# A change to a kernel

A Trainium2 kernel in raw Bass. Each change is traced through the code before it is run; then its result is given, and at the end why.

## The inputs

The reference program's inputs, by name, type and shape:

~~~text
L0_attn_a_x: float32 [2, 1024, 128]
L0_attn_a_w_qkv: float32 [384, 128]
L0_attn_a_w_proj: float32 [128, 128]
L0_attn_a_b_proj: float32 [128]
L0_attn_a_lambda_q1: float32 [4]
L0_attn_a_lambda_k1: float32 [4]
L0_attn_a_lambda_q2: float32 [4]
L0_attn_a_lambda_k2: float32 [4]
L0_attn_a_sub_norm_w: float32 [8]
L0_attn_b_Wq: float32 [128, 128]
L0_attn_b_Wk: float32 [128, 128]
L0_attn_b_Wv: float32 [128, 128]
L0_attn_b_Wo: float32 [128, 128]
L0_attn_b_bo: float32 [128]
L0_ffn_centroids: float32 [64, 128]
L0_ffn_expert_biases: float32 [64]
L0_ffn_Ws_up: float32 [128, 64]
L0_ffn_Ws_down: float32 [64, 128]
L0_ffn_W_up: float32 [64, 128, 64]
L0_ffn_W_down: float32 [64, 64, 128]
~~~

## The kernel

This version passes the check below. Parts that the changes do not touch are left out, as marked.

~~~python
from contextlib import ExitStack
import numpy as np
import concourse.bass as bass
from concourse import mybir
F32 = mybir.dt.float32
F32R = mybir.dt.float32r
BF16 = mybir.dt.bfloat16
ALU = mybir.AluOpType
ACT = mybir.ActivationFunctionType
AX_X = mybir.AxisListType.X
P = 128
BATCH, SEQ, DIM = 2, 1024, 128
NT = BATCH * SEQ // P
TB = SEQ // P
TOK = BATCH * SEQ
BANK = 512
NCH = TOK // BANK
SHIFTS = 4 * BANK // P
# ... lines 19 to 22 left out
R = 4
GPB = SUBS // R
NG = BATCH * GPB
# ... lines 26 to 53 left out
PAIRS = E // 2
FULL = PAIRS // 2
WIDES = FULL + 1
LAG = 4
FPLACES = 4
HPLACES = LAG + 1
ZSLOTS = 3
# ... lines 61 to 71 left out
ITEM = max_pass_items()
def max_slots():
# ... lines 74 to 76 left out
    before = [max((m for m in range(max(0, it - 3), it) if start[m] == start[it]), default=None) for it in range(len(ITEM))]
    return start, before
# ... lines 79 to 81 left out
def score_tiles():
    tiles = {}
    for g in range(-LEAD, NQ + 4):
        for p in range(R):
            if 0 <= g < NQ:
                tiles["score", g, p] = len(tiles)
            if p == 1 and output_at(g) is not None:
                tiles["out", output_at(g)] = len(tiles)
            if p == 1 and shift_at(g) is not None:
                tiles["shift", shift_at(g)] = len(tiles)
    return tiles
TILE = score_tiles()
# ... lines 94 to 104 left out
UP_PARTS = 2 * UP_PIECES
D_ITEM = ring_order([("qk", j, c) for c in range(NCH) for j in range(2)])
SIDE = {
    NQ - 11: [("heads_T", 0)], NQ - 10: [("proj", 0), ("stats", ("f", 0))], NQ - 9: [("norm", ("f", 0))],
    NQ - 7: [("x_T", ("f", 0))], NQ - 6: [("affinity", 0)], NQ - 5: [("top", 0)], NQ - 4: [("sum", 0)], NQ - 2: [("gate_T", 0)],
    (0, 2): [("heads_T", 1)], (0, 4): [("proj", 1), ("stats", ("f", 1))], (0, 6): [("norm", ("f", 1))],
    (0, 8): [("x_T", ("f", 1))], (0, 9): [("affinity", 1)], (0, 10): [("top", 1)], (0, 12): [("sum", 1)],
    (0, 14): [("heads", 1)], (0, 15): [("gate_T", 1)],
# ... lines 113 to 124 stand in the diff
for n, b in ((2, 0), (4, 1)):
    c, f = 2 * b + 1, 2 * b + NCH
    also((n, 5), ("y_T", n - 1), ("stats", ("b", c)))
    also((n, 7), ("norm", ("b", c)))
    also((n, 9), ("x_T", ("b", c)))
    also((n, 10), ("gram", b))
    also((n, 11), ("gram_k", b))
    also((n, 12), ("q_k", b))
    also((n, 13), ("energy", b))
    also((n, 14), ("soft_exp", b), ("soft_mix", b))
    also((n, 15), ("mix_T", b))
    also((n, 16), ("v_mix", b))
    also((n + 1, 0), ("v_all", 2 * b), ("v_all", 2 * b + 1), ("mix_out", b))
# ... lines 138 to 159 stand in the diff
    n, w = divmod(g, WIDES)
    return n * FULL + min(w, FULL)
def is_full(g):
    return g % WIDES < FULL
DVE_SIDE = ("proj", "stats", "norm", "y_T", "out_b", "top", "sum")
POOL_SIDE = ("stats", "x_T", "affinity", "top", "sum", "heads")
POOL_BUSY = 6
def works(where, stages):
    return any(st[0] in stages for st in SIDE.get(where, ()))
def low_on_pool(g):
    here = divmod(g + 1, WIDES)
    if not POOL_BUSY <= g < 2 * NCH * WIDES - 5:
        return False
    if works(here, POOL_SIDE) or works(here, ("norm",)) or works(divmod(g + 2, WIDES), ("norm",)):
        return False
    return (works(here, DVE_SIDE) or here[1] % 3 == 0)
# ... lines 176 to 182 stand in the diff
TAIL_SIDE = [st for st, late in SIDE_ITEMS if not late]
TAIL_ITEMS = sum(not late for _, late in SIDE_ITEMS)
FREED_DVE = ring_order([st for st, late in SIDE_ITEMS if st[0] in BY_DVE or not late])
FREED_ACT = ring_order([st for st, late in SIDE_ITEMS if st[0] in BY_ACT and late])
SIDE_ORDER = [st for st, _ in SIDE_ITEMS]
LN = ring_order([("a", c) for c in range(NCH)] + [st[1] for k in SIDE_STEPS for st in SIDE[k] if st[0] == "stats"])
TAIL_BANK, DOWN_BANK, SIDE_BANK = 1, 6, 7
def score_banks():
    wide, bank = TILE["score", NQ - LEAD + 1, 0], []
    for n in range(len(TILE)):
        bank.append(4 + n % 3 if n < wide else 3 if n == wide else bank[n - 4])
    bank[TILE["out", 2 * NG - 1]] = DOWN_BANK
    before = [max((m for m in range(max(0, n - 8), n) if bank[m] == bank[n]), default=None) for n in range(len(TILE))]
    return bank, before
SCORE_BANK, TILE_BEFORE = score_banks()
def side_bank(item):
    return TAIL_BANK if SIDE_ITEM[item] < TAIL_ITEMS else SIDE_BANK
# ... lines 200 to 205 stand in the diff
                 w_q, w_k, w_v, w_o, b_o, cent, e_bias, ws_up, ws_down, w_up, w_down, out):
    ctx = ExitStack()
    with ctx:
        used = {}
        def sb(name, shape, dt=F32, where=ctx):
            used[where] = used.get(where, 0) + int(np.prod(shape[1:])) * (2 if dt == BF16 else 4)
            return where.enter_context(nc.sbuf_tensor(name, shape, dt))
        def sem(name):
            return ctx.enter_context(nc.semaphore(name))
        X = sb("X", [P, NT, DIM])
        XC = sb("XC", [P, NT, DIM])
        SQ = sb("SQ", [P, NT, DIM])
        XT = sb("XT", [P, TOK])
# ... lines 219 to 223 left out
        WSUL = sb("WSUL", [P, P], F32R); WSDL = sb("WSDL", [P, DIM], F32R)
        WUH = sb("WUH", [P, E * F], F32R); WDH = sb("WDH", [P, PAIRS * DIM], F32R)
        WSUH = sb("WSUH", [P, P], F32R); WSDH = sb("WSDH", [P, DIM], F32R)
        ident = sb("ident", [P, P]); identb = sb("identb", [P, P], BF16)
# ... lines 228 to 242 left out
        O = XT[:].rearrange("p (g t v) -> p g t v", g=NG, t=TB)
# ... lines 244 to 247 left out
        PARTS = sb("PARTS", [P, BATCH, 3, 2, SEQ], BF16, where=prep)
# ... lines 249 to 252 left out
        PR = sb("PR", [P, PRING, R, BANK], where=attn)
# ... lines 254 to 256 left out
        OTS = sb("OTS", [P, 2, BANK], where=attn)
# ... lines 258 to 261 left out
        KA = sb("KA", [P, 2, R // 2, BANK], BF16, where=attn)
        NEGMAX = sb("NEGMAX", [P, 2, SHIFTS], where=attn); SHR = sb("SHR", [P, SHIFTS], where=attn)
# ... lines 264 to 266 left out
        HF = sb("HF", [P, FPLACES, 2, BANK])
        HH = sb("HH", [P, HPLACES, 2, BANK], F32R); HL = sb("HL", [P, HPLACES, 2, BANK], F32R)
        YS = sb("YS", [P, BANK])
# ... lines 270 to 277 left out
        XH = sb("XH", [P, TOK], F32R); XL = sb("XL", [P, TOK], F32R)
        CWT = sb("CWT", [E, BANK]); GATE = sb("GATE", [P, GSLOTS, 2, BANK])
# ... lines 280 to 283 left out
        PS = ctx.enter_context(nc.psum_tensor("PS", [P, 8, BANK], F32))
        q_stack = nc.dram_tensor("q_stack", (NG, R, HD_A, SLOTS, SEQ), BF16, kind="Internal").ap()
        k_stack = nc.dram_tensor("k_stack", (NG, R, HD_A, SLOTS, SEQ), BF16, kind="Internal").ap()
        gate_d = nc.dram_tensor("gate_d", (2 * NCH, E, BANK), F32, kind="Internal").ap()
        mixed_d = nc.dram_tensor("mixed_d", (BATCH, S0, HD_B, HEADS_B, S1), F32, kind="Internal").ap()
# ... lines 289 to 298 left out
        st_w = [sem(f"st_w{b}") for b in range(BATCH)]
# ... lines 300 to 309 left out
        side_full, side_act, side_dve = sem("side_full"), sem("side_act"), sem("side_dve")
# ... lines 311 to 313 left out
        xh_ok, xl_ok = sem("xh_ok"), sem("xl_ok")
# ... lines 315 to 318 left out
        hh_ok, hl_ok, hl_pool, down_ok = sem("hh_ok"), sem("hl_ok"), sem("hl_pool"), sem("down_ok")
        y_evac = sem("y_evac")
        blk_ok, en_in, en_exp, mix_in = (sem(n) for n in ("blk_ok", "en_in", "en_exp", "mix_in"))
        mix_w = [sem(f"mix_w{b}") for b in range(BATCH)]
        mix_r = [sem(f"mix_r{b}") for b in range(BATCH)]
        stored = sem("stored")
        def evacuated(item):
            if item in FREED_DVE:
                return side_dve, FREED_DVE[item] + 1
            return side_act, FREED_ACT[item] + 1
        def part_of(part, j, c):
            return PARTS[:, c // 2, part, j, c % 2 * BANK:(c % 2 + 1) * BANK]
# ... lines 331 to 343 left out
        def _(sp):
            x_rows = x.rearrange("b (n p) c -> p (b n) c", p=P)
            def load_x(c):
                sp.dma_start(X[:, 4 * c:4 * c + 4, :], x_rows[:, 4 * c:4 * c + 4, :]).then_inc(ld_x[c], 16)
# ... lines 348 to 363 left out
            for part, made in enumerate((qk_hi, qk_mid)):
                for j in range(2):
                    sp.wait_ge(made, 2 * NCH // BATCH - 1 + j)
# ... lines 367 to 378 left out
            def load_max(u, g):
                for rp in range(R // 2):
                    if g == 0 and rp:
                        sp.wait_ge(qa_ld[0], MAX_LOADS // 2)
                    for h in range(2):
                        strips = slice(2 * STRIP * h, 2 * STRIP * (h + 1))
                        sp.dma_start(QA[strips, u, rp, :],
                                     q_stack[g, 2 * rp:2 * rp + 2].rearrange("r d c n -> (r d c) n")).then_inc(qa_ld[u], 16)
                        sp.dma_start(KA[strips, u, rp, :],
                                     k_stack[g, 2 * rp:2 * rp + 2, :, :, h * BANK:(h + 1) * BANK].rearrange("r d c n -> (r d c) n")
# ... lines 389 to 391 left out
            def load_up(part):
                es = slice(part * E // UP_PARTS, (part + 1) * E // UP_PARTS)
                sp.dma_start(RAWU[:].rearrange("d (e f) -> d e f", f=F)[:, es, :],
                             w_up[es, :, :].rearrange("e d f -> d e f")).then_inc(ld_up, 16)
            def shift_rows(s, half):
# ... lines 397 to 400 left out
                sp.dma_start(QB[SHIFT_SLOT:P:SLOTS, u, half * BANK:(half + 1) * BANK], SHT[:, half, :]).then_inc(sh_r, 16)
# ... lines 402 to 416 left out
                        sp.wait_ge(st_w[1], STACK_WRITES)
                if more:
                    sp.wait_ge(m_full, ITEM["max", QPG * s + QPG - 1, 1] + 1)
                    load_max(u, s + 2)
                if s < UP_PIECES:
                    for half in range(2):
                        load_up(2 * s + half)
# ... lines 424 to 432 stand in the diff
            write_gates(0)
            for n in range(2 * NCH):
                sp.wait_ge(gate_w, 16 * (n + 1))
                gates = gate_d[n].rearrange("(w u h) t -> w h u t", u=2, h=2)
                for w in range(FULL):
                    k = n * FULL + w
                    if k >= GSLOTS:
                        sp.wait_ge(hf_ok, k - GSLOTS + 1)
                    for h in range(2):
# ... lines 442 to 452 stand in the diff
            def link(ins):
                nsteps[0] += 1
                ins.then_inc(pool_step, 1)
                pool.wait_ge(pool_step, nsteps[0])
            link(nc.gpsimd.memset(ident[:], 0.0))
            nc.gpsimd.affine_select(out=ident[:], in_=ident[:], compare_op=ALU.not_equal, fill=1.0, base=0,
                                    pattern=[[-1, P]], channel_multiplier=1).then_inc(ident_ok, 1)
            pool.wait_ge(ident_ok, 1)
            nc.gpsimd.tensor_copy(identb[:], ident[:]).then_inc(identb_ok, 1)
# ... lines 462 to 467 left out
            def newton(r, t, v, done):
                link(nc.gpsimd.tensor_tensor(t, r, r, op=ALU.mult))
                link(nc.gpsimd.tensor_tensor(t, t, v, op=ALU.mult))
                link(nc.gpsimd.tensor_scalar(t, t, -0.5, 1.5, ALU.mult, ALU.add))
# ... lines 472 to 491 left out
            def split_up(k):
                cols = slice(k * BANK, (k + 1) * BANK)
                pool.wait_ge(ld_up, 16 * UP_PARTS // UP_PIECES * (k + 1))
                link(nc.gpsimd.tensor_tensor(WUH[:, cols], RAWU[:, cols], ZERO[:, 0:1].to_broadcast([P, BANK]), op=ALU.add))
                nc.gpsimd.tensor_tensor(WUL[:, cols], RAWU[:, cols], WUH[:, cols].bitcast(F32), op=ALU.subtract).then_inc(w_lo, 1)
# ... lines 497 to 501 left out
            def shift_parts(hs):
                pool.wait_ge(m_free, ITEM["max", TB * hs + TB - 1, 1] + 1)
                u = hs % 2
                top, rest = (t.rearrange("p (r t) -> p r t", r=R) for t in (NEGMAX[:, u, :], SHR[:]))
                nc.gpsimd.tensor_tensor(SHP[:, u, :, 0, :], top, ZERO[:].rearrange("p (r t) -> p r t", r=R), op=ALU.add).then_inc(sh_split, 1)
                pool.wait_ge(sh_split, (4 * hs + 1))
                nc.gpsimd.tensor_tensor(rest, top, SHP[:, u, :, 0, :], op=ALU.subtract).then_inc(sh_split, 1)
                pool.wait_ge(sh_split, (4 * hs + 2))
                nc.gpsimd.tensor_tensor(SHP[:, u, :, 1, :], rest, ZERO[:].rearrange("p (r t) -> p r t", r=R), op=ALU.add).then_inc(sh_split, 1)
# ... lines 511 to 521 left out
            link(nc.gpsimd.tensor_tensor(lam_p[:, :, 0:2], lam_p[:, :, 0:2], lam_p[:, :, 2:4], op=ALU.add))
            nc.gpsimd.tensor_tensor(lam_s[:], lam_p[:, :, 0], lam_p[:, :, 1], op=ALU.add).then_inc(lam_in, 1)
# ... lines 524 to 527 left out
            for n, (dst, src, hi) in enumerate(((WSUL, RAWSU, WSUH), (WSDL, RAWSD, WSDH))):
# ... lines 529 to 531 left out
            link(nc.gpsimd.tensor_scalar(neg_lam[:], neg_lam[:], -LAMBDA_INIT, None, ALU.add))
            def output(k):
# ... lines 534 to 540 left out
                nc.gpsimd.tensor_scalar(ORT[:], ORT[:], -1.0, 2.0, ALU.mult, ALU.add).then_inc(o_step, 1)
# ... lines 542 to 549 left out
                nc.gpsimd.tensor_tensor(O[:, k // 2, 4 * (k % 2):4 * (k % 2) + 4, :].rearrange("p t (h v) -> p (t h) v", v=VD),
                                        tm[:, :, 0, :], tm[:, :, 1, :], op=ALU.add).then_inc(o_done, 1)
            def heads_norm(k):
# ... lines 553 to 555 left out
                link(nc.gpsimd.tensor_tensor(rms_q[:, :, 0:4], rms_q[:, :, 0:4], rms_q[:, :, 4:8], op=ALU.add))
                link(nc.gpsimd.tensor_tensor(rms_q[:, :, 0:2], rms_q[:, :, 0:2], rms_q[:, :, 2:4], op=ALU.add))
                link(nc.gpsimd.tensor_tensor(rms_v[:], rms_q[:, :, 0], rms_q[:, :, 1], op=ALU.add))
                link(nc.gpsimd.tensor_scalar(rms_v[:], rms_v[:], 1.0 / VD, EPS_A, ALU.mult, ALU.add))
# ... lines 560 to 562 left out
                link(nc.gpsimd.tensor_scalar(rms_t[:], rms_t[:], -0.5, 1.5, ALU.mult, ALU.add))
# ... lines 564 to 572 left out
            for hs in range(1, 2 * NG):
# ... lines 574 to 581 left out
                if hs == 3:
                    pool.wait_ge(ln_xn, NCH)
                    nc.gpsimd.tensor_tensor(X[:], X[:], BPROJ[:].unsqueeze(1).to_broadcast([P, NT, DIM]), op=ALU.add).then_inc(xb_ok, 1)
# ... lines 585 to 588 left out
            def side(where):
                for stage, arg in SIDE.get(where, ()):
                    if stage == "heads":
                        heads(arg)
                    elif stage == "x_T" and arg[0] == "f":
                        cols = slice(chunk_of(arg) * BANK, (chunk_of(arg) + 1) * BANK)
                        pool.wait_ge(xh_ok, arg[1] + 1)
                        nc.gpsimd.tensor_tensor(XL[:, cols], XT[:, cols], XH[:, cols].bitcast(F32), op=ALU.subtract).then_inc(xl_ok, 1)
                    elif stage == "stats":
                        root_of(arg)
                    elif stage == "affinity":
                        pool.wait_ge(*evacuated(("affinity", arg)))
                        nc.gpsimd.tensor_tensor(BI, AFF, EBIAS[:].unsqueeze(1).to_broadcast([P, 4, E]), op=ALU.add).then_inc(bi_ok, 1)
                    elif stage == "top":
# ... lines 603 to 605 left out
                    elif stage == "sum":
                        pool.wait_ge(wrec_ok, arg + 1)
                        if arg:
                            pool.wait_ge(*evacuated(("gate_T", arg - 1)))
                        nc.gpsimd.tensor_tensor(CH, EX, wrec[:].unsqueeze(2).to_broadcast([P, 4, E]), op=ALU.mult).then_inc(ch_ok, 1)
                    elif stage == "x_T":
                        tiles = X[:, 4 * arg[1]:4 * arg[1] + 4, :]
                        pool.wait_ge(ln_xn, LN[arg] + 1)
                        nc.gpsimd.tensor_tensor(tiles, tiles, BO[:].unsqueeze(1).to_broadcast([P, 4, DIM]), op=ALU.add).then_inc(x_biased, 1)
            def low(g):
                pool.wait_ge(hh_ok, g + 1)
                if g >= HPLACES:
                    pool.wait_ge(down_ok, g - HPLACES + 1)
                k, f, u = g % HPLACES, g % FPLACES, 2 if is_full(g) else 1
                nc.gpsimd.tensor_tensor(HL[:, k, 0:u, :], HF[:, f, 0:u, :], HH[:, k, 0:u, :].bitcast(F32),
# ... lines 621 to 629 left out
            for g in range(2 * NCH * WIDES):
                n, w = divmod(g, WIDES)
# ... lines 632 to 636 left out
            if low_on_pool(2 * NCH * WIDES - 1):
                low(2 * NCH * WIDES - 1)
        @block.scalar
        def _(act):
            def evac(key, dst, src):
                n = A_ITEM[key]
                act.wait_ge(a_full, n + 1)
                nc.scalar.activation(dst, src(a_bank(n)), ACT.Copy).then_inc(a_free, 1)
            def transposed(c):
                evac(("xT", c), XT[:, c * BANK:(c + 1) * BANK], lambda n: PS[:, n, :])
# ... lines 647 to 650 left out
            def high_part(j, c):
                n = D_ITEM["qk", j, c]
                act.wait_ge(d_full, n + 1)
                nc.scalar.activation(part_of(0, j, c), PS[:, 4 + n % 4, :], ACT.Copy).then_inc(qk_hi, 1)
            def middle_part(j, c):
                n = D_ITEM["qk", j, c]
                act.wait_ge(qk_r1, n + 1)
                nc.scalar.activation(part_of(1, j, c), R1[:, n % 4, :], ACT.Copy).then_inc(qk_mid, 1)
# ... lines 659 to 661 left out
            def centroids():
                n = A_ITEM["centT"]
                act.wait_ge(a_full, n + 1)
                nc.scalar.activation(CT[:], PS[:, a_bank(n), 0:E], ACT.Copy)
                nc.scalar.activation(WVT[:], PS[:, a_bank(n), E:E + DIM], ACT.Copy).then_inc(a_free, 1)
# ... lines 667 to 692 left out
            nc.scalar.activation(WDH[:], RAWD[:], ACT.Copy).then_inc(w_hi, 1)
# ... lines 694 to 707 left out
            for dst, src in ((WSUH, RAWSU), (WSDH, RAWSD)):
                nc.scalar.activation(dst[:], src[:], ACT.Copy).then_inc(w_hi, 1)
            act.wait_ge(first_ld, FIRST_LOADS)
            act.wait_ge(st_w[0], STACK_WRITES)
            def exp_quad(s):
# ... lines 713 to 716 left out
                for p, r in enumerate(SCORE_ORDER):
# ... lines 718 to 722 left out
                    if p == 1 and output_at(s) is not None and output_at(s) < DVE_OUT:
                        copy_out(output_at(s))
            def evac_out(k):
# ... lines 726 to 728 left out
                nc.scalar.activation(OTS[:, k % 2, :], PS[:, 7, :], ACT.Copy).then_inc(o_evac, 1)
            def copy_out(k):
# ... lines 731 to 734 left out
                nc.scalar.activation(OSB[:, k % 2, :, :], PS[:, SCORE_BANK[n], :].rearrange("p (m v) -> p m v", v=STRIP)[:, :, 0:VD + 1],
                                     ACT.Copy).then_inc(out_ok, 1)
            def side_evac(item, dst, src, func=ACT.Copy):
                act.wait_ge(side_full, SIDE_ITEM[item] + 1)
                nc.scalar.activation(dst, src, func).then_inc(side_act, 1)
            def side(where, routing=False, mid=False):
                for item in SIDE.get(where, ()) if routing else side_work(where, mid):
                    stage, arg = item
                    bank = side_bank(item) if item in SIDE_ITEM else None
                    if routing and (stage != "affinity" or item in TAIL_SIDE):
                        continue
                    if item in TAIL_SIDE:
                        if stage == "affinity":
                            act.wait_ge(*evacuated(item))
                            nc.scalar.activation(EX, AFF, ACT.Exp, scale=-1.0).then_inc(ex_ok, 1)
                    elif stage == "heads_T":
                        side_evac(item, XT[:, arg * BANK:(arg + 1) * BANK], PS[:, bank, :])
                    elif stage == "x_T":
                        cols = slice(chunk_of(arg) * BANK, (chunk_of(arg) + 1) * BANK)
# ... lines 754 to 766 stand in the diff
                            continue
                        act.wait_ge(*evacuated(item))
                        act.wait_ge(ch_ok, arg)
                        nc.scalar.activation(EX, AFF, ACT.Sigmoid).then_inc(ex_ok, 1)
                    elif stage == "gate_T":
                        act.wait_ge(gate_w, 16 * arg)
                        side_evac(item, CWT[:], PS[0:E, bank, :])
# ... lines 774 to 776 left out
                    elif stage == "mix_T":
                        side_evac(item, MIX[:], PS[:, bank, 0:DIM])
                    elif stage == "v_all":
# ... lines 780 to 782 left out
                        side_evac(item, VP[:, :, h * (S1 // 2):(h + 1) * (S1 // 2)],
                                  PS[:, bank, :].rearrange("p (j i) -> p i j", i=S0))
                    elif stage == "mix_out":
                        act.wait_ge(*evacuated(("v_all", 2 * arg + 1)))
                        act.dma_start(mixed_d[arg].rearrange("i d a j -> (d a) i j"), VP[:]).then_inc(mix_w[arg], 16)
                    elif stage == "mix_back":
                        act.wait_ge(mix_w[arg], 16)
                        if arg:
                            act.wait_ge(*evacuated(("out_b", 1)))
                        act.dma_start(RT[:], mixed_d[arg].rearrange("i d a j -> (i d) (a j)")).then_inc(mix_r[arg], 16)
            def high(g):
                if g >= HPLACES:
                    act.wait_ge(down_ok, g - HPLACES + 1)
# ... lines 796 to 799 left out
                k, f, u = g % HPLACES, g % FPLACES, 2 if is_full(g) else 1
                nc.scalar.activation(HH[:, k, 0:u, :], HF[:, f, 0:u, :], ACT.Copy).then_inc(hh_ok, 1)
            def silu(g):
                act.wait_ge(z_full, g + 1)
                z = 2 * (g % ZSLOTS)
                if is_full(g):
                    nc.scalar.activation(PS[:, z:z + 2, :], PS[:, z:z + 2, :], ACT.Silu).then_inc(silu_ok, 1)
                    return
                if g >= FPLACES:
                    act.wait_ge(hh_ok, g - FPLACES + 1)
# ... lines 810 to 818 stand in the diff
            silu(0)
            silu(1)
            for g in range(2 * NCH * WIDES):
                n, w = divmod(g, WIDES)
                side((n, w))
                if g > 1:
                    silu(g)
                if n and w == LAG - 1:
                    chunk_sum(n - 1)
                side((n, w), mid=True)
                if g:
# ... lines 830 to 836 stand in the diff
            nsteps = [0]
            def link(ins):
                nsteps[0] += 1
                ins.then_inc(dve_step, 1)
                dve.wait_ge(dve_step, nsteps[0])
            def stats(key):
                n, c = LN[key], chunk_of(key)
                for t in range(4):
                    last = nc.vector.bn_stats(ln_st[:, n % 2, t, :], X[:, 4 * c + t, :])
# ... lines 846 to 849 left out
                nc.vector.tensor_scalar(ln_ve[:, n % 2, :], ln_mv[:, n % 2, :, 1], LN_EPS, None, ALU.add).then_inc(ln_var, 1)
            def norm(key):
                n, c = LN[key], chunk_of(key)
                dve.wait_ge(ln_r_ok, n + 1)
                for t in range(4):
                    last = nc.vector.tensor_scalar(XC[:, 4 * c + t, :], X[:, 4 * c + t, :], ln_mv[:, n % 2, t, 0:1],
# ... lines 856 to 874 left out
            for c in range(NCH):
                dve.wait_ge(ld_x[c], 16)
                stats(("a", c))
                if 1 <= c <= 2:
                    norm(("a", c - 1))
            rest(0, 0)
            norm(("a", 2))
# ... lines 882 to 886 left out
            norm(("a", 3))
            dve.wait_ge(ident_ok, 1)
            link(nc.vector.tensor_reduce(T8[:], ident[:].rearrange("p (a d) -> p d a", d=HD_B), axis=AX_X, op=ALU.add))
            link(nc.vector.tensor_reduce(H16[:], ident[:].rearrange("p (a d) -> p a d", d=HD_B), axis=AX_X, op=ALU.add))
# ... lines 891 to 895 left out
            def max_quad(s):
                for key in quad_items(s):
                    if key[2] == 0 and shift_at(s) is not None:
# ... lines 899 to 910 left out
                if not quad_items(s) and shift_at(s) is not None:
# ... lines 912 to 930 left out
            def gated(g):
# ... lines 932 to 934 left out
                if g >= FPLACES:
                    dve.wait_ge(hh_ok, g - FPLACES + 1)
                    dve.wait_ge(hl_ok, lows_before(g - FPLACES + 1, False))
                    dve.wait_ge(hl_pool, lows_before(g - FPLACES + 1, True))
                nc.vector.tensor_tensor(HF[:, k, :, :], PS[:, z:z + 2, :], GATE[:, h % GSLOTS, :, :], op=ALU.mult).then_inc(hf_ok, 1)
            def low(g):
                if g >= HPLACES:
                    dve.wait_ge(down_ok, g - HPLACES + 1)
                dve.wait_ge(hh_ok, g + 1)
                k, f, u = g % HPLACES, g % FPLACES, 2 if is_full(g) else 1
                nc.vector.tensor_tensor(HL[:, k, 0:u, :], HF[:, f, 0:u, :], HH[:, k, 0:u, :].bitcast(F32),
                                        op=ALU.subtract).then_inc(hl_ok, 1)
            def side(where):
                for item in SIDE.get(where, ()):
                    stage, arg = item
                    bank = side_bank(item) if item in SIDE_ITEM else None
                    if item in FREED_DVE:
                        dve.wait_ge(side_full, SIDE_ITEM[item] + 1)
                    if item in TAIL_SIDE and stage == "heads_T":
                        nc.vector.tensor_copy(XT[:, arg * BANK:(arg + 1) * BANK], PS[:, bank, :]).then_inc(side_dve, 1)
                    elif item in TAIL_SIDE and stage == "x_T":
                        cols = slice(chunk_of(arg) * BANK, (chunk_of(arg) + 1) * BANK)
                        nc.vector.tensor_copy(XT[:, cols], PS[:, bank, :])
                        nc.vector.tensor_copy(XH[:, cols], PS[:, bank, :]).then_inc(xh_ok, 1)
                        dve.wait_ge(xh_ok, arg[1] + 1)
                        dve.sem_inc(side_dve, 1)
                    elif item in TAIL_SIDE and stage == "affinity":
                        nc.vector.tensor_copy(AFF, PS[:, bank, 0:4 * E].rearrange("p (t e) -> p t e", e=E)).then_inc(side_dve, 1)
                    elif item in TAIL_SIDE and stage == "gate_T":
                        nc.vector.tensor_copy(CWT[:], PS[0:E, bank, :]).then_inc(side_dve, 1)
                    elif stage in ("proj", "out_b"):
                        tiles = X[:, 4 * arg:4 * arg + 4, :].rearrange("p t c -> p (t c)")
                        if stage == "proj":
                            dve.wait_ge(xb_ok, 1)
# ... lines 969 to 977 stand in the diff
                        dve.wait_ge(*evacuated(before))
                        stats(arg)
                    elif stage == "norm":
                        norm(arg)
                    elif stage == "top":
                        if isinstance(where, int):
                            dve.wait_ge(ex_ok, arg + 1)
                            link(nc.vector.tensor_scalar(EX, EX, 1.0, None, ALU.add))
# ... lines 986 to 994 left out
                    elif stage == "sum":
                        dve.wait_ge(picked, arg + 1)
                        link(nc.vector.tensor_reduce(wsum[:], EX, axis=AX_X, op=ALU.add))
                        link(nc.vector.tensor_scalar(wsum[:], wsum[:], 1e-8, None, ALU.add))
                        nc.vector.reciprocal(wrec[:], wsum[:]).then_inc(wrec_ok, 1)
                    elif stage == "gram":
                        nc.vector.tensor_copy(GRAM[:], PS[:, bank, 0:DIM]).then_inc(side_dve, 1)
                    elif stage == "gram_k":
                        nc.vector.tensor_copy(GK[:], PS[:, bank, 0:DIM]).then_inc(side_dve, 1)
                    elif stage == "q_k":
# ... lines 1005 to 1007 left out
                        nc.vector.tensor_reduce(QKR[:], QK[:].rearrange(by_head, d=HD_B), axis=AX_X, op=ALU.add).then_inc(side_dve, 1)
                    elif stage == "energy":
                        link(nc.vector.tensor_reduce(en_m[:], PS[:, bank, 0:HEADS_B], axis=AX_X, op=ALU.max))
                        nc.vector.tensor_scalar(EN[:], PS[:, bank, 0:HEADS_B], en_m[:], None, ALU.subtract).then_inc(side_dve, 1)
                        dve.wait_ge(*evacuated(item))
                        dve.sem_inc(en_in, 1)
                    elif stage == "soft_mix":
                        dve.wait_ge(en_exp, arg + 1)
                        link(nc.vector.tensor_reduce(en_s[:], EN[:], axis=AX_X, op=ALU.add))
# ... lines 1017 to 1021 left out
                    elif stage == "v_mix":
                        nc.vector.tensor_copy(VMIX[:].rearrange("p (d a) -> p a d", a=HEADS_B),
                                              PS[:, bank, 0:DIM].rearrange("p (a d) -> p a d", d=HD_B)).then_inc(side_dve, 1)
# ... lines 1025 to 1033 left out
            for g in range(2 * NCH * WIDES):
                n, w = divmod(g, WIDES)
# ... lines 1036 to 1040 left out
            if not low_on_pool(2 * NCH * WIDES - 1):
                low(2 * NCH * WIDES - 1)
            side((2 * NCH, 0))
        @block.tensor
        def _(pe):
            mm = nc.tensor.matmul
            def ring(key, items, full, free, put):
# ... lines 1048 to 1050 left out
                put(a_bank(n) if items is A_ITEM else 4 + n % 4).then_inc(full, 1)
            def transposes(tiles):
                def put(n):
                    for j, t in enumerate(tiles):
                        last = nc.tensor.transpose(PS[:, n, j * P:j * P + t.shape[0]], t, ident[0:t.shape[0], 0:t.shape[0]])
                    return last
                return put
            def warm(times):
                for _ in range(times):
                    mm(PS[:, 7, :], identb[:], ONES[:, 0:BANK], start=True, stop=True)
# ... lines 1061 to 1066 left out
            def chunk(w, c):
                return lambda n: mm(PS[:, n, :], w, XT[:, c * BANK:(c + 1) * BANK], start=True, stop=True)
# ... lines 1069 to 1082 left out
            def values(c):
# ... lines 1084 to 1088 left out
                tokens(XT, WT[:, 2, :], c)(a_bank(n)).then_inc(a_full, 1)
            def centroids():
# ... lines 1091 to 1093 left out
                nc.tensor.transpose(PS[:, a_bank(n), 0:E], CENT[:], ident[0:E, 0:E])
                nc.tensor.transpose(PS[:, a_bank(n), E:E + DIM], WB[:, 2, :], ident[:]).then_inc(a_full, 1)
# ... lines 1096 to 1117 left out
            def m_items(which):
                for key in which:
                    it = ITEM[key]
                    e = MAX_SLOT[it]
                    if MAX_BEFORE[it] is not None:
# ... lines 1123 to 1127 left out
                    if hs == 0:
                        strip = slice(STRIP * r, STRIP * (r + 1))
                        for h in range(2):
                            last = mm(PS[:, e + h, :], QB[strip, 0, nt * P:(nt + 1) * P],
                                      KB[strip, 0, h * BANK:(h + 1) * BANK], start=True, stop=True)
# ... lines 1133 to 1152 left out
            def bank_free(n):
                before = TILE_BEFORE[n]
                if before is not None:
                    kind, *at = TILE_NAME[before]
# ... lines 1157 to 1164 left out
            def scores(s, p):
# ... lines 1166 to 1175 left out
                strip = slice(STRIP * r, STRIP * (r + 1))
                mm(PS[:, SCORE_BANK[n], :], KB[strip, u, mt * P:(mt + 1) * P],
                   QB[strip, u, half * BANK:(half + 1) * BANK], start=True, stop=True).then_inc(s_full, 1)
            def out_tile(k):
# ... lines 1180 to 1182 left out
                for j in range(4):
                    last = nc.tensor.transpose(PS[:, SCORE_BANK[n], j * P:(j + 1) * P], OTS[:, k % 2, j * P:(j + 1) * P], ident[:])
                last.then_inc(s_full, 1)
            def weighted_values(s, h):
# ... lines 1187 to 1196 left out
                cols = slice(h * BANK // 2, (h + 1) * BANK // 2) if mt else slice(0, BANK)
                for r in range(R):
                    last = mm(PS[STRIP * r:STRIP * (r + 1), 7, cols], VG[:, u, mt, r // 2, :], PR[:, s % PRING, r, cols],
# ... lines 1200 to 1202 left out
            def quad(s):
# ... lines 1204 to 1210 left out
                if output_at(s) is not None:
                    out_tile(output_at(s))
                if shift_at(s) is not None:
# ... lines 1214 to 1221 left out
                if s >= NQ - BODY + HEAD_Q:
                    side(s)
                if valued:
                    weighted_values(s - 1, 1)
            def side(where, mid=False):
                for item in side_work(where, mid):
                    stage, arg = item
                    bank = side_bank(item) if item in SIDE_ITEM else None
# ... lines 1230 to 1236 stand in the diff
                    if stage == "heads_T":
                        pe.wait_ge(heads_ok, arg // 2 + 1)
                        last = transposes([XC[:, 4 * arg + j, :] for j in range(4)])(bank)
                    elif stage == "proj":
                        pe.wait_ge(*evacuated(("heads_T", arg)))
                        last = tokens(XT, WT[:, 3, :], arg)(bank)
                    elif stage == "x_T":
                        c = chunk_of(arg)
                        pe.wait_ge(ln_xn, LN[arg] + 1)
                        last = transposes([XC[:, 4 * c + j, :] for j in range(4)])(bank)
                    elif stage == "affinity":
                        pe.wait_ge(*evacuated(("x_T", ("f", arg))))
                        for j in range(4):
                            t = 4 * (arg % NCH) + j
                            last = mm(PS[:, bank, j * E:(j + 1) * E], XT[:, t * P:(t + 1) * P], CT[:], start=True, stop=True)
                    elif stage == "gate_T":
# ... lines 1253 to 1261 stand in the diff
                            last = mm(PS[:, bank, 0:DIM], t, t, start=j == 0, stop=j == TB - 1)
                    elif stage == "gram_k":
                        pe.wait_ge(*evacuated(("gram", arg)))
                        last = mm(PS[:, bank, 0:DIM], GRAM[:], WB[:, 1, :], start=True, stop=True)
                    elif stage == "q_k":
                        pe.wait_ge(*evacuated(("gram_k", arg)))
                        last = mm(PS[:, bank, 0:DIM], WB[:, 0, :], GK[:], start=True, stop=True)
                    elif stage == "energy":
                        pe.wait_ge(blk_ok, 1)
                        pe.wait_ge(*evacuated(("q_k", arg)))
                        last = mm(PS[:, bank, 0:HEADS_B], BLK[:], QKR[:], start=True, stop=True)
                    elif stage == "mix_T":
                        pe.wait_ge(mix_in, arg + 1)
                        last = nc.tensor.transpose(PS[:, bank, 0:DIM], MIXT[:], ident[:])
                    elif stage == "v_mix":
                        pe.wait_ge(*evacuated(("mix_T", arg)))
                        last = mm(PS[:, bank, 0:DIM], WVT[:], MIX[:], start=True, stop=True)
                    elif stage == "v_all":
                        pe.wait_ge(*evacuated(("v_mix", arg // 2)))
                        pe.wait_ge(*evacuated(("x_T", ("b", arg))))
                        last = chunk(VMIX[:], arg)(bank)
                    elif stage == "out_b":
# ... lines 1284 to 1289 stand in the diff
                return mm(dst, al, bh, start=False, stop=last)
            def up(g):
                n, w = divmod(g, WIDES)
                cols = slice(n % NCH * BANK, (n % NCH + 1) * BANK)
                if g >= ZSLOTS:
                    before = g - ZSLOTS
                    if is_full(before):
                        pe.wait_ge(hf_ok, full_before(before) + 1)
                    else:
                        pe.wait_ge(silu_ok, before + 1)
                for u in range(2 if w < FULL else 1):
                    j = 2 * w + u
                    wh, wl = (WUH[:, j * P:(j + 1) * P], WUL[:, j * P:(j + 1) * P]) if w < FULL else (WSUH[:], WSUL[:])
                    last = split3(PS[:, 2 * (g % ZSLOTS) + u, :], wh, wl, XH[:, cols], XL[:, cols], True, True)
                last.then_inc(z_full, 1)
            def down(g):
                n, w = divmod(g, WIDES)
                k = g % HPLACES
                if w == 0 and n:
                    pe.wait_ge(y_evac, n)
                pe.wait_ge(hh_ok, g + 1)
                if low_on_pool(g):
                    pe.wait_ge(hl_pool, lows_before(g + 1, True))
                else:
                    pe.wait_ge(hl_ok, lows_before(g + 1, False))
                for u in range(2 if w < FULL else 1):
                    j = 2 * w + u
                    wh, wl = (WDH[:, j * DIM:(j + 1) * DIM], WDL[:, j * DIM:(j + 1) * DIM]) if w < FULL else (WSDH[:], WSDL[:])
                    last = split3(PS[:, DOWN_BANK, :], wh, wl, HH[:, k, u, :], HL[:, k, u, :], j == 0, w == FULL)
                last.then_inc(down_ok, 1)
# ... lines 1320 to 1325 left out
            pe.wait_ge(*evacuated(("gate_T", 0)))
# ... lines 1327 to 1331 left out
            for g in range(2 * NCH * WIDES):
                n, w = divmod(g, WIDES)
                if g == LAG:
                    pe.wait_ge(out_ok, 2 * NG)
                side((n, w))
                if w == 0 and n:
                    pe.wait_ge(xl_ok, n + 1)
                if g > 1:
                    up(g)
# ... lines 1341 to 1348 stand in the diff
        "L0_attn_b_Wq", "L0_attn_b_Wk", "L0_attn_b_Wv", "L0_attn_b_Wo", "L0_attn_b_bo", "L0_ffn_centroids",
        "L0_ffn_expert_biases", "L0_ffn_Ws_up", "L0_ffn_Ws_down", "L0_ffn_W_up", "L0_ffn_W_down"]
_OUTS = [((BATCH, SEQ, DIM), "float32")]
def kernel(**inputs):
    import numpy as _np
    import concourse.bacc as _bacc
    from concourse import mybir as _mybir
# ... lines 1356 to 1368 left out
~~~

## The check

Each version is built for the chip and then run in the instruction-level simulator with its race detector on. The run must end, and the outputs must be finite and agree with the reference within bounds. A version can fail by a data race, a semaphore race, a deadlock, NaN or inf, wrong values, a read of memory that it has not written, or a refusal by the build. The simulator fills memory that was never written with NaN and refuses most reads of bytes that still belong to an earlier tile.

## Change 1, to the kernel above

~~~diff
--- before.py
+++ after.py
@@ -113,12 +113,12 @@
     (1, 2): [("heads_T", 2)], (1, 4): [("proj", 2), ("stats", ("f", 2))], (1, 5): [("y_T", 0), ("stats", ("b", 0))],
     (1, 6): [("norm", ("f", 2))], (1, 7): [("norm", ("b", 0))], (1, 8): [("x_T", ("f", 2))], (1, 9): [("affinity", 2)],
     (1, 10): [("top", 2), ("heads_T", 3)], (1, 11): [("x_T", ("b", 0))], (1, 12): [("sum", 2), ("proj", 3), ("stats", ("f", 3))],
-    (1, 14): [("norm", ("f", 3))], (1, 15): [("gate_T", 2)], (1, 16): [("x_T", ("f", 3))],
-    (2, 0): [("affinity", 3)], (2, 1): [("top", 3)], (2, 3): [("sum", 3)], (2, 7): [("gate_T", 3)],
+    (1, 14): [("norm", ("f", 3))], (1, 15): [("gate_T", 2)],
+    (2, 0): [("x_T", ("f", 3))], (2, 1): [("affinity", 3)], (2, 2): [("top", 3)], (2, 4): [("sum", 3)], (2, 8): [("gate_T", 3)],
     (4, 0): [("affinity", 5)], (4, 1): [("top", 5)], (4, 3): [("sum", 5)], (4, 7): [("gate_T", 5)],
     (6, 0): [("affinity", 7)], (6, 1): [("top", 7)], (6, 3): [("sum", 7)], (6, 6): [("gate_T", 7)], (6, 7): [("y_T", 5)],
     (7, 5): [("y_T", 6)],
-    (8, 0): [("y_T", 7)],
+    (8, 0): [("y_T", 7), ("y_T_end", 7)],
 }
 def also(where, *items):
     SIDE[where] = SIDE.get(where, []) + list(items)
@@ -138,22 +138,21 @@
     also((n + 1, 2), ("mix_back", b))
     also((n + 1, 5), ("out_b", 2 * b), ("stats", ("f", f)))
     also((n + 1, 6), ("out_b", 2 * b + 1), ("stats", ("f", f + 1)))
-    also((n + 1, 7), ("y_T", n), ("norm", ("f", f)))
+    also((n + 1, 7), ("norm", ("f", f)), ("y_T", n))
     also((n + 1, 8), ("norm", ("f", f + 1)))
     also((n + 1, 9), ("x_T", ("f", f)))
     if b == 0:
         also((n + 1, 9), ("stats", ("b", 2)))
     also((n + 1, 10), ("affinity", f))
     also((n + 1, 11), ("top", f), ("x_T", ("f", f + 1)))
-    if b == 0:
-        also((n + 1, 11), ("norm", ("b", 2)))
     also((n + 1, 12), ("sum", f))
     if b == 0:
+        also((n + 2, 4), ("norm", ("b", 2)))
         also((n + 2, 8), ("x_T", ("b", 2)))
-    also((n + 1, 15), ("gate_T", f))
+    also((n + 1, 15 if b else 14), ("gate_T", f))
 MID_PAIR = ([("x_T", ("f", 1)), ("affinity", 1)]
             + [(stage, b) for stage in ("mix_T", "v_mix", "mix_out", "mix_back") for b in range(BATCH)]
-            + [("v_all", 2 * b + 1) for b in range(BATCH)])
+            + [("v_all", 2 * b + 1) for b in range(BATCH)] + [("y_T", 2), ("y_T", 4)])
 def side_work(where, mid=False):
     return [item for item in SIDE.get(where, ()) if (item in MID_PAIR) == mid]
 def full_before(g):
@@ -176,7 +175,7 @@
 def lows_before(g, pool):
     return sum(low_on_pool(k) == pool for k in range(g))
 SIDE_STEPS = sorted([k for k in SIDE if isinstance(k, int)]) + sorted([k for k in SIDE if not isinstance(k, int)])
-BY_DVE = ("proj", "y_T", "out_b", "gram", "gram_k", "q_k", "energy", "v_mix")
+BY_DVE = ("proj", "y_T", "y_T_end", "out_b", "gram", "gram_k", "q_k", "energy", "v_mix")
 BY_ACT = ("heads_T", "x_T", "affinity", "gate_T", "mix_T", "v_all")
 SIDE_ITEMS = [(st, not isinstance(k, int)) for k in SIDE_STEPS for st in SIDE[k] if st[0] in BY_DVE + BY_ACT]
 SIDE_ITEM = ring_order([st for st, _ in SIDE_ITEMS])
@@ -200,6 +199,10 @@
 def bank_before(item):
     n = SIDE_ITEM[item]
     return SIDE_ORDER[n - 1] if n else None
+def y_tiles(item):
+    if item[1] < 2 * NCH - 1:
+        return 0, 4
+    return (0, 2) if item[0] == "y_T" else (2, 4)
 def chunk_of(key):
     return key[1] % NCH
 def hybrid_layer(nc, x, w_qkv, w_proj, b_proj, lam_q1, lam_k1, lam_q2, lam_k2, sub_w,
@@ -424,9 +427,10 @@
             for s in range(NG):
                 group_loads(s, s < NG - 2)
             rows_out = out.rearrange("b (n p) c -> p (b n) c", p=P)
-            def store(c):
-                sp.wait_ge(*evacuated(("y_T", NCH + c)))
-                sp.dma_start(rows_out[:, 4 * c:4 * c + 4, :], X[:, 4 * c:4 * c + 4, :]).then_inc(stored, 16)
+            def store(stage, c, first, end):
+                sp.wait_ge(*evacuated((stage, NCH + c)))
+                tiles = slice(4 * c + first, 4 * c + end)
+                sp.dma_start(rows_out[:, tiles, :], X[:, tiles, :]).then_inc(stored, 16)
             def write_gates(n):
                 sp.wait_ge(*evacuated(("gate_T", n)))
                 sp.dma_start(gate_d[n], CWT[:]).then_inc(gate_w, 16)
@@ -442,11 +446,12 @@
                         sp.dma_start(GATE[E * h:E * (h + 1), k % GSLOTS, :, :],
                                      gates[w, h].partition_broadcast(E)).then_inc(gate_ld[k % GSLOTS], 16)
                     if n > NCH and w == 9:
-                        store(n - NCH - 1)
+                        store("y_T", n - NCH - 1, 0, 4)
                 if n < 2 * NCH - 1:
                     write_gates(n + 1)
-            store(NCH - 1)
-            sp.wait_ge(stored, 16 * NCH)
+            store("y_T", NCH - 1, 0, 2)
+            store("y_T_end", NCH - 1, 2, 4)
+            sp.wait_ge(stored, 16 * (NCH + 1))
         @block.gpsimd
         def _(pool):
             nsteps = [0]
@@ -754,13 +759,10 @@
                         act.wait_ge(side_full, SIDE_ITEM[item] + 1)
                         if arg[0] == "b" or arg[1] >= NCH:
                             act.wait_ge(xl_ok, arg[1] % NCH + 1)
-                        if arg[0] == "b":
-                            nc.scalar.activation(XT[:, cols], PS[:, bank, :], ACT.Copy).then_inc(side_act, 1)
-                        else:
-                            nc.scalar.activation(XT[:, cols], PS[:, bank, :], ACT.Copy)
-                            nc.scalar.activation(XH[:, cols], PS[:, bank, :], ACT.Copy).then_inc(xh_ok, 1)
-                            act.wait_ge(xh_ok, arg[1] + 1)
-                            act.sem_inc(side_act, 1)
+                        nc.scalar.activation(XT[:, cols], PS[:, bank, :], ACT.Copy).then_inc(side_act, 1)
+                        if arg[0] == "f":
+                            act.wait_ge(*evacuated(item))
+                            nc.scalar.activation(XH[:, cols], XT[:, cols], ACT.Copy).then_inc(xh_ok, 1)
                     elif stage == "affinity":
                         if not routing:
                             side_evac(item, AFF, PS[:, bank, 0:4 * E].rearrange("p (t e) -> p t e", e=E))
@@ -810,9 +812,9 @@
                     act.wait_ge(hl_ok, lows_before(g - FPLACES + 1, False))
                     act.wait_ge(hl_pool, lows_before(g - FPLACES + 1, True))
                 nc.scalar.activation(HF[:, g % FPLACES, 0, :], PS[:, z, :], ACT.Silu).then_inc(silu_ok, 1)
-            def chunk_sum(n):
-                act.wait_ge(down_ok, (n + 1) * WIDES)
-                nc.scalar.activation(YS[:], PS[:, DOWN_BANK, :], ACT.Copy).then_inc(y_evac, 1)
+            def chunk_sum(n, first=0, end=BANK):
+                act.wait_ge(down_ok, (n + 1) * WIDES + (first > 0))
+                nc.scalar.activation(YS[:, first:end], PS[:, DOWN_BANK, first:end], ACT.Copy).then_inc(y_evac, 1)
             for s in range(NQ):
                 exp_quad(s)
                 side(s)
@@ -830,7 +832,8 @@
                     high(g - 1)
                 side((n, w), True)
             high(2 * NCH * WIDES - 1)
-            chunk_sum(2 * NCH - 1)
+            chunk_sum(2 * NCH - 1, 0, BANK // 2)
+            chunk_sum(2 * NCH - 1, BANK // 2, BANK)
             side((2 * NCH, 0))
         @block.vector
         def _(dve):
@@ -969,9 +972,10 @@
                         else:
                             dve.wait_ge(x_biased, arg + 1)
                         nc.vector.tensor_tensor(tiles, tiles, PS[:, bank, :], op=ALU.add).then_inc(side_dve, 1)
-                    elif stage == "y_T":
-                        tiles = X[:, 4 * (arg % NCH):4 * (arg % NCH) + 4, :].rearrange("p t c -> p (t c)")
-                        nc.vector.tensor_tensor(tiles, tiles, PS[:, bank, :], op=ALU.add).then_inc(side_dve, 1)
+                    elif stage in ("y_T", "y_T_end"):
+                        first, end = y_tiles(item)
+                        tiles = X[:, 4 * (arg % NCH) + first:4 * (arg % NCH) + end, :].rearrange("p t c -> p (t c)")
+                        nc.vector.tensor_tensor(tiles, tiles, PS[:, bank, first * P:end * P], op=ALU.add).then_inc(side_dve, 1)
                     elif stage == "stats":
                         c = chunk_of(arg)
                         before = {"f": ("proj", c) if arg[1] < NCH else ("out_b", c), "b": ("y_T", c)}[arg[0]]
@@ -1230,7 +1234,9 @@
                     if item not in SIDE_ITEM:
                         continue
                     before = bank_before(item)
-                    if before is not None:
+                    if stage == "y_T_end":
+                        pass
+                    elif before is not None:
                         pe.wait_ge(*evacuated(before))
                     elif SIDE_ITEM[item] == 0:
                         pe.wait_ge(m_free, ITEM["max", NQ - 1, 1] + 1)
@@ -1253,9 +1259,10 @@
                         pe.wait_ge(ch_ok, arg + 1)
                         for j in range(4):
                             last = nc.tensor.transpose(PS[0:E, bank, j * P:(j + 1) * P], CH[:, j, :], ident[:])
-                    elif stage == "y_T":
-                        pe.wait_ge(y_evac, arg + 1)
-                        last = transposes([YS[:, j * P:(j + 1) * P] for j in range(4)])(bank)
+                    elif stage in ("y_T", "y_T_end"):
+                        pe.wait_ge(y_evac, arg + 1 + (stage == "y_T_end"))
+                        for j in range(*y_tiles(item)):
+                            last = nc.tensor.transpose(PS[:, bank, j * P:(j + 1) * P], YS[:, j * P:(j + 1) * P], ident[:])
                     elif stage == "gram":
                         for j in range(TB):
                             t = XC[:, arg * TB + j, :]
@@ -1284,6 +1291,13 @@
                         pe.wait_ge(mix_r[arg // 2], 16)
                         last = tokens(RT, WB[:, 3, :], arg % 2)(bank)
                     last.then_inc(side_full, 1)
+            def down_end():
+                w, k = FULL, (2 * NCH * WIDES - 1) % HPLACES
+                pe.wait_ge(hh_ok, 2 * NCH * WIDES)
+                pe.wait_ge(hl_ok, lows_before(2 * NCH * WIDES, False))
+                for h in range(2):
+                    cols = slice(h * BANK // 2, (h + 1) * BANK // 2)
+                    split3(PS[:, DOWN_BANK, cols], WSDH[:], WSDL[:], HH[:, k, 0, cols], HL[:, k, 0, cols], False, h == 1).then_inc(down_ok, 1)
             def split3(dst, ah, al, bh, bl, first, last):
                 mm(dst, ah, bh, start=first, stop=False)
                 mm(dst, ah, bl, start=False, stop=False)
@@ -1341,8 +1355,9 @@
                 side((n, w), mid=True)
                 if g >= LAG:
                     down(g - LAG)
-            for g in range(2 * NCH * WIDES - LAG, 2 * NCH * WIDES):
+            for g in range(2 * NCH * WIDES - LAG, 2 * NCH * WIDES - 1):
                 down(g)
+            down_end()
             side((2 * NCH, 0))
 _INS = ["L0_attn_a_x", "L0_attn_a_w_qkv", "L0_attn_a_w_proj", "L0_attn_a_b_proj", "L0_attn_a_lambda_q1",
         "L0_attn_a_lambda_k1", "L0_attn_a_lambda_q2", "L0_attn_a_lambda_k2", "L0_attn_a_sub_norm_w",
~~~

### Trace

1. The hunks, in the diff's order.
   - SIDE: `x_T ("f",3)` moves to (2,0); affinity, top, sum and gate_T of 3 move to (2,1), (2,2), (2,4), (2,8); `y_T_end` 7 joins (8,0).
   - Also-loop: `norm f` now precedes `y_T n`; `norm ("b",2)` moves from (3,11) to (4,4); gate_T 4 moves to (3,14). MID_PAIR gains y_T 2 and 4.
   - BY_DVE gains `y_T_end`; `y_tiles` is new.
   - `store` takes a stage and a tile range; `stored` now ends at 16*5.
   - ACT x_T: XH is made from XT, and `side_act` rises earlier.
   - `chunk_sum` takes columns, and the last one is split in two (YS, bank 6, `down_ok`, `y_evac`).
   - DVE y_T reads a column range of its bank; `y_T_end` skips the bank wait on PE; PE transposes by range.
   - `down_end` replaces the last `down`.

2. Moved routing of chunk 3. The wide steps run w = 0..16, so WIDES = 17, FULL = 16, and there are 8*17 = 136 values of g. `up` for n = 3 starts at g = 51 behind `pe.wait_ge(xl_ok, n + 1)` = 4. x_T f3 is at g = 34, and Pool makes XL there after `xh_ok` 4. At (2,0) PE issues the x_T transposes in `side` before its wait for `xl_ok` 3, which f2 at (1,8) supplies. No cycle. The chain (2,1), (2,2), (2,4), (2,8) keeps its order, and SP needs gate_T 3 only in `write_gates(3)`, after its n = 2 loads. Closed.

3. `norm ("b",2)` at (4,4). Its stats are at (3,9), and `ln_mv[:, n % 2]` has two places. Could a later stats overwrite its place first? The next stats is b3 at (4,5), after (4,4) on DVE. The norm order f4 (3,7), f5 (3,8), b2 (4,4), b3 (4,7) matches LN's order, so the `ln_xn` counts stay right. x_T b2 at (4,8) and gram 1 at (4,10) come later. y_T 2 at (3,7) has already updated X chunk 2 before the stats, which wait for it. Closed.

4. y_T 2 and 4 as mid items, at (3,7) and (5,7). PE issues `up(g)` first, then the transposes. Could DVE block in its side work on y_T while PE's `up(g)` waits for DVE? `up(g)` needs `hf_ok` or `silu_ok` of g-3, made in earlier steps. `y_evac` 3 comes from ACT at (3,3). y_T is the only ring item of that step, so PE's order still follows SIDE_ORDER. Closed. gate_T 4 at (3,14) follows sum at (3,12) through `ch_ok`.

5. ACT x_T. The lines are `activation(XT[:, cols], PS[:, bank, :], ACT.Copy).then_inc(side_act, 1)`, then `act.wait_ge(*evacuated(item))`, then XH from XT. The wait for its own increment covers the same-engine read after write. May PE reuse the bank early? XH no longer reads the bank, so the earlier release is sound. Pool reads XT and XH after `xh_ok`, which follows both. A later "b" x_T overwrites XT behind `xl_ok`, hence after the XH read. XH is an F32R destination written by an activation, as before. Closed.

6. Counts at the end. `down` for g = 0..134 brings `down_ok` to 135. `down_end` adds one per half: 136, then 137. `chunk_sum(7, 0, 256)` waits for 8*17 + 0 = 136; the second call waits for 137. `y_evac` is 7 from chunks 0..6, then 8 and 9. y_T 7 waits for 8 and y_T_end for 7 + 1 + 1 = 9. Stores: three full ones plus two halves make 5*16 = 80, which is the wait. All agree. `down_end` waits only on `hl_ok`; `low_on_pool(135)` is false since 135 is not below 136 - 5, so DVE makes that low part. Closed.

7. Accumulation in `down_end`. Its matmuls have start False, onto columns that `down` with j = 0 started and pair matmuls have written. The bits are set on all 512 columns, so each half adds. Halves are columns 0:256 and 256:512, each getting three products. Values are right. The first half ends with stop False; the Trainium skill says in "PSUM — Partial Sum Buffer" that last_mm has no observable effect on hardware and that hardware allows a synchronised partial read. Closed for values.

8. Who else uses bank 6 then? PE issues h = 0, whose third matmul raises `down_ok` to 136, and at once h = 1: three matmuls into `PS[:, DOWN_BANK, 256:512]`, with no wait between. ACT wakes at 136 and runs `activation(YS[:, 0:256], PS[:, DOWN_BANK, 0:256])`. Is there any edge between ACT's read and the h = 1 writes? PE never waits on `y_evac` inside `down_end`, and ACT's first call does not wait for 137. So a PE write and an ACT read of bank 6, all 128 partitions, are unordered. The columns are disjoint, but the same PSUM page states that two engines on one bank and quadrant collide even at disjoint columns, and that the hardware does not arbitrate. Three 256-column matmuls and an activation starting on the first half's signal overlap in time. This one stands.

9. The same shape at the side bank. y_T 7 transposes into columns 0:256 of bank 7 and raises `side_full`; DVE then reads `PS[:, bank, 0:256]`. y_T_end takes `pass` in place of `pe.wait_ge(*evacuated(before))`, so PE is held only by `y_evac` 9. That comes from ACT's second copy and says nothing of DVE's read. PE writing columns 256:512 of bank 7 and DVE reading 0:256 have no edge either: a second bank conflict.

10. YS. ACT writes the second half, columns 256:512, while PE transposes 0:256: disjoint bytes in SBUF, no conflict. YS's earlier reader, y_T 6 at (7,5), precedes the last `down_ok` on PE. The stores write disjoint tiles, and each waits for its own DVE add. Closed.

11. Weighing. Every count, order and value traced here closes, and no deadlock appears. What remains is two engines in one PSUM bank without an edge, first in bank 6 between `down_end`'s second half and `chunk_sum`'s first half, where overlap follows directly from the signalling. A detector that compares bytes only would let it through, since the columns are disjoint; one that compares banks stops it. The forecast is a data race by a PSUM bank conflict at bank 6.

Verdict before the run: it fails with a data race (chance of passing: 30 in 100).

### Result

The version failed with a data race.

~~~text
PsumBankConflict: PSUM bank conflict (core 0): Activation READ(PS) and the earlier PE WRITE(PS) both use PSUM bank 6, partitions 0-31, and nothing orders them: the earlier instruction is PE instruction #5989 and engine Activation is only synchronized with PE instructions through #5986.
Prior Instruction I-17560 :  PE Matmult out=[dt.float32@PS_set+3328:[[4096, 128], [1, 256]]] in=[dt.float32r@HH_set+256:[[5120, 128], [1, 256]], dt.float32r@WSDL_set:[[128, 128], [1, 128]]] start_tensor_calc=False stop_tensor_calc=True tile_size=(128, 128) tile_position=(0, 0)  update:S[down_ok]++1
Current Instruction I-6148 : ACT Activation wait:S[down_ok]>=136 out=[dt.float32@YS_set:[[512, 128], [1, 256]]] in=[dt.float32@PS_set+3072:[[4096, 128], [1, 256]], 0, 1, 0] func=ActivationFunctionType.Copy  update:S[y_evac]++1
~~~

## Trying a fix

Step 8 found this: the ACT read waiting for `down_ok` 136 covers PE only through #5986, while #5989 writes bank 6 from column 256 (offset 3328). A repair must hold both copies until 137. Step 9's bank 7 conflict goes too: `y_T_end` gets idle `TAIL_BANK`, keeping its early start.

~~~diff
--- before.py
+++ after.py
@@ -196,5 +196,5 @@
 SCORE_BANK, TILE_BEFORE = score_banks()
 def side_bank(item):
-    return TAIL_BANK if SIDE_ITEM[item] < TAIL_ITEMS else SIDE_BANK
+    return TAIL_BANK if SIDE_ITEM[item] < TAIL_ITEMS or item[0] == "y_T_end" else SIDE_BANK
 def bank_before(item):
     n = SIDE_ITEM[item]
@@ -814,5 +814,5 @@
                 nc.scalar.activation(HF[:, g % FPLACES, 0, :], PS[:, z, :], ACT.Silu).then_inc(silu_ok, 1)
             def chunk_sum(n, first=0, end=BANK):
-                act.wait_ge(down_ok, (n + 1) * WIDES + (first > 0))
+                act.wait_ge(down_ok, (n + 1) * WIDES + (n == 2 * NCH - 1))
                 nc.scalar.activation(YS[:, first:end], PS[:, DOWN_BANK, first:end], ACT.Copy).then_inc(y_evac, 1)
             for s in range(NQ):
~~~

Both last copies now follow all six matmuls of `down_end`, and `down_ok` does reach 137, so no deadlock. Bank 1 was last used by g = 132, whose DVE read `up(135)` awaits through `hf_ok`; g = 135 uses bank 0 alone. PE and DVE both take the bank from `side_bank`. Copies, transposes, adds and stores stay in halves. The remaining risk is a fault in left-out lines or in the final values that the first stop hid. Chance of passing: 87 in 100.

The patched version passed the check.

The run confirms the cure at bank 6; nothing was run on a chip. It gives up the overlap of the first copy with the second half's matmuls, so the column split in `down_end` no longer serves a printed waiter; later stages stay in halves. "A repair must hold both copies until 137" is too strong: the second already waited for 137, and with the last `down` unsplit, as before the change, a wait for 136 would order both. The bank 7 hunk was not tested alone.

## Why change 1 failed

The rule that decides the case is in the PSUM page of the Trainium skill: two engines on one bank and quadrant collide at the same time, disjoint columns included. Before the change, `down` raised `down_ok` once for the whole last step, and `chunk_sum` waited for that count, after every matmul into the bank.

A chip would be harmed whenever the two accesses overlap: by the PSUM page the hardware does not arbitrate, error 1004 results and colliding reads mostly return wrong data.

The trace in hindsight. The forecast was right, and step 8 decided it. One clause of step 6 is false as written: `down_end` does not wait "only on `hl_ok`", since it first runs `pe.wait_ge(hh_ok, 2 * NCH * WIDES)`; what it lacks is the `hl_pool` wait, and the step's conclusion holds. The second conflict, in step 9, follows from the printed `pass`, but the failing run stopped before it: not run. The patched version does not have it, since `side_bank` returns `TAIL_BANK`, bank 1, for `y_T_end`, which leaves the `pass` harmless there. The pass bears out the final counts of step 6: 137 for `down_ok`, 9 for `y_evac` and 80 for `stored` are all waited for. Step 4's claim about steps g-3 rests partly on left-out lines of the loops.

To carry over. When a change splits one PSUM tile into column halves so that a reader may start on the first, check whether the writer's second half targets the same bank and quadrant with no wait on that reader; disjoint columns do not make it safe.
